# A change to a kernel

A Trainium2 kernel in raw Bass. Each change is traced through the code before it is run; then its result is given, and at the end why.

## The inputs

The reference program's inputs, by name, type and shape:

~~~text
x: float32 [12500, 128]
src: int32 [412500]
dst: int32 [412500]
edge_attr_64: float32 [412500, 64]
edge_weight: float32 [412500]
L0_gnn_W_msg_w: float32 [128, 192]
L0_gnn_W_msg_b: float32 [128]
L0_gnn_W_msg2_w: float32 [128, 128]
L0_gnn_W_msg2_b: float32 [128]
L0_gnn_W_apply_w: float32 [128, 256]
L0_gnn_W_apply_b: float32 [128]
L1_gnn_W_self: float32 [128, 128]
L1_gnn_b_self: float32 [128]
L1_gnn_W_nb: float32 [128, 128]
L1_gnn_b_nb: float32 [128]
L1_gnn_gamma: float32 [128]
L1_gnn_beta: float32 [128]
~~~

## The kernel

This version passes the check below. Parts that the changes do not touch are left out, as marked.

~~~python
import concourse.bass as bass
from concourse import mybir
from contextlib import ExitStack
F32 = mybir.dt.float32
BF16 = mybir.dt.bfloat16
I32 = mybir.dt.int32
ALU = mybir.AluOpType
ACT = mybir.ActivationFunctionType
AX = mybir.AxisListType
ds = bass.ds
P = 128
N = 12500
E = 412500
DE = 64
G = 4
T = -(-E // (P * G)) * G
EP = T * P
NG = T // G
NBODY = NG // 8
NPOOL = -(-NG // 8)
NTF, NREST = divmod(N, P)
NBATCH = -(-(N + P) // (P * G))
NT = NBATCH * G
NP = NT * P
LEN = EP // P
PARTS = 8
BIG = 3.4028234e38
LN_EPS = 1e-5
NORM_EPS = 1e-9
FILLS = -(-T // 512)
WS = ["wn", "wa1", "w2", "wa2", "wself", "wnb"]
BS = ["b_msg", "b2", "b_apply", "b_self", "b_nb", "gamma", "beta"]
def gnn(nc, x, edge_t, src_ring, dst_halo, dst_tiles, tile_base, weight_flat, mats, we, rows, out):
    p_table = nc.dram_tensor("p_table", (NP, P), F32, kind="Internal").ap()
    h_table = nc.dram_tensor("h_table", (NP, P), F32, kind="Internal").ap()
    ht_rows = nc.dram_tensor("ht_rows", (NBATCH * P, G * P), F32, kind="Internal").ap()
    self_rows = nc.dram_tensor("self_rows", (NP, P), F32, kind="Internal").ap()
    coef_flat = [nc.dram_tensor(n, (EP,), F32, kind="Internal").ap() for n in ("inv_flat", "alpha_flat")]
    with ExitStack() as ctx:
        def sb(name, shape, dt=F32):
            return ctx.enter_context(nc.sbuf_tensor(name, shape, dt))
        def sem(name):
            return ctx.enter_context(nc.semaphore(name))
        acc = sb("acc", [P, NP])
        xq = sb("xq", [P, NT, P])
# ... lines 46 to 59 left out
        onec = sb("onec", [P, 1])
        zeroc = sb("zeroc", [P, 1])
        eps = sb("eps", [P, 1])
        stat6 = sb("stat6", [P, NT, 6])
        mean = sb("mean", [P, NT])
        var = sb("var", [P, NT])
        sc_a = sb("sc_a", [P, NT])
        sc_b = sb("sc_b", [P, NT])
        keep = sb("keep", [P, 4])
# ... lines 69 to 72 left out
        def bias_rows(n):
            return bias3[:, bias_at[n]:bias_at[n] + 1, :].to_broadcast([P, G, P])
        def over4(n):
            return brow[:, BS.index(n):BS.index(n) + 1, :].to_broadcast([P, G, P])
        def four(ap):
            return ap.rearrange("p (t f) -> p t f", f=P)
        def flat(ap):
            return ap.rearrange("p t f -> p (t f)")
        def tiles(ap):
            return [ap[:, t * P:(t + 1) * P] for t in range(G)]
        def batch(c):
            return ds(c * (G * P), G * P)
        def q_rows(c):
            return xq[:, ds(c * G, G), :]
        def q_tile(c, t):
            return flat(xq[:, ds(c * G + t, 1), :])
        def u_tile(c, t):
            return acc[:, ds(c * (G * P) + t * P, P)]
        def of_tile(arr, c, t):
            return arr[:, ds(c * G + t, 1)]
        def scan_arrays(room):
            halo = room[:, 0:LEN + 2].bitcast(I32)
            eq = room[:, 3 * LEN + 2:3 * LEN + 2 + (LEN + 2) // 2].bitcast(BF16)[:, 0:LEN + 1]
            return halo, room[:, 0:LEN], room[:, LEN + 2:2 * LEN + 2], room[:, 2 * LEN + 2:3 * LEN + 2], eq
        cnt_arrays = scan_arrays(acc)
        soft_arrays = scan_arrays(flat(xq[:, :, :]))
        place = [work[:, 512 * n:512 * n + 512] for n in range(10)]
        stage = four(work[:, 10 * 512:])
        wgt = work[:, 10 * 512:10 * 512 + LEN]
        ef_ring, m1t_sb, m2_sb = work[0:DE, 0:2048], place[6:8], place[8:10]
        ring4 = [rows_ring[:, 4 * n:4 * n + 4, :] for n in range(6)]
        normed0, ht0, p_out = ring4[0:2], [flat(r) for r in ring4[2:4]], [flat(r) for r in ring4[4:6]]
        rest, split = flat(rows_ring[:, 24:28, :]), flat(rows_ring[:, 28:30, :]).bitcast(BF16)
        ht_in, sums_in, h2_out = place[4], place[2:4], place[6:10]
        h2_in, h2t, self_out = place[8:10], place[0:2], place[4:6]
        squares, self_in, fin = place[6:8] + place[2:4], place[4:6] + place[8:10], place[0:2]
        banks = [ctx.enter_context(nc.psum_tensor(f"bank{i}", [P, G * P], F32)) for i in range(8)]
        ps_z, ps_m1t, ps_m2, ps_agg = banks[0:2], banks[2:4], banks[4:6], banks[6:8]
        ps_nb = banks[2:6]
        names = """weights_loaded counts_in_loaded soft_in_loaded tile_arrays_loaded pad_zeroed constants_made
            vector_order pool_order pool_turns vector_turns
            bias_ready var0_ready root0_ready normed0_ready normed0_turned ht0_ready p_in_psum p_ready
            ends_ready ends_turned ends_read carry_ready carry_turned carry_read
            less_max_ready exp_ready scalars_ready scalars_stored
            scalars_staged scalars_turned coef_filled sums_zeroed0 dloc_ready x_reloaded
            counts_made m1t_in_psum m1t_ready m2_in_psum m2_ready onehot0_ready sums0_in_psum sums0_added
            ht_loaded pre_in_psum pre_added x1_in_psum x1_added var1_ready root1_ready scale1_ready h2_ready sums_zeroed1
            h2_turned h2t_ready self_in_psum self_ready
            onehot1_ready sums1_in_psum sums1_added
            squares_ready norms_in_psum norm_root_ready nb_sums_copied nb_in_psum u_ready
            unit_arg_ready unit_root_ready var2_ready root2_ready centred_ready scaled_ready fin_ready""".split()
        S = {n: sem(n) for n in names}
        pair_names = "ht_stored p_stored h2_loaded self_stored out_stored edges_loaded idx0_loaded idx1_loaded"
        S2 = {n: [sem(f"{n}_{h}") for h in range(2)] for n in pair_names.split()}
        S2 |= {n: [sem(f"{n}_{h}") for h in range(4)] for n in ("h2_stored", "self_loaded")}
        s_x = [sem(f"x_loaded_{n}") for n in range(4)]
        s_rows = [[sem(f"rows{layer}_gathered_{k}") for k in range(8)] for layer in range(2)]
        s_idx = [S2["idx0_loaded"], S2["idx1_loaded"]]
        block = ctx.enter_context(nc.Block())
        def later(c, lag=1):
            return not isinstance(c, int) or c >= lag
        def each(eng, count, body):
            body(0)
            with eng.Fori(1, count) as c:
                body(c)
        def rounds(eng, body, slots, lag=0):
            for c in range(slots):
                body(c, c, 0)
            with eng.Fori(1, NBATCH // slots) as i:
                for h in range(slots):
                    body(slots * i + h, h, i)
            for c in range(NBATCH // slots * slots, NBATCH + lag):
                body(c, c % slots, c // slots)
        def pairs(eng, body, lag=0):
            rounds(eng, body, 2, lag)
        def used(slots, h):
            return (NBATCH - 1 - h) // slots + 1
        def has(c, lag=0):
            return not isinstance(c, int) or 0 <= c - lag < NBATCH
        def before(c, h, i):
            return c - 1, 1 - h, (i if h else i - 1)
        def bodies(eng, body, between=(), beside=None):
            between = dict(between)
            body(0)
            at = 1
            for stop in [*sorted(between), PRE]:
                if stop > at:
                    with eng.Fori(at, stop) as i:
                        body(i)
                at = stop
                if stop in between:
                    between[stop]()
            beside = beside or body
            beside(PRE)
            with eng.Fori(PRE + 1, PRE + NBATCH - 1) as i:
                beside(i)
            beside(PRE + NBATCH - 1)
            with eng.Fori(PRE + NBATCH, NBODY) as i:
                body(i)
            for i in range(NBODY, NPOOL + 1):
                body(i)
        def live(i, k, lag):
            return not isinstance(i, int) or 0 <= 8 * i + k - lag < NG
        class Order:
            def __init__(self, eng, s):
                self.eng, self.s, self.start, self.n = eng, s, 0, 0
            def link(self, ins):
                self.n += 1
                ins.then_inc(self.s, 1)
                self.eng.wait_ge(self.s, self.start + self.n)
            def rounds(self, body, slots):
                start = self.start + self.n
                def counted(c, h, i):
                    self.start, self.n = start + c, 0
                    body(c, h, i)
                    assert self.n == 1
                rounds(self.eng, counted, slots)
                self.start, self.n = start + NBATCH, 0
        CHUNKS1 = [range(0, 6), range(6, 12), range(12, 18), range(18, 23), range(23, NBATCH)]
        def columns(arr, chunk):
            return arr[:, chunk[0] * G:(chunk[-1] + 1) * G]
        STRIDE = 4
        at_step = [1 + STRIDE * (n + 1) for n in range(11)]
        PRE = at_step[-1] + 6
        parts = [0, 24, 48, 72, NTF]
        @block.sync
        def _(sp):
            def tiled(table, t0, t1):
                return table[t0 * P:t1 * P, :].rearrange("(t p) f -> p t f", p=P)
            def table_rows(table, c):
                return table[ds(c * (G * P), G * P), :].rearrange("(t p) f -> p t f", p=P)
            sp.dma_start(cnt_arrays[0], dst_halo).then_inc(S["counts_in_loaded"], 16)
            sp.dma_start(xq[:, 0:parts[1], :], tiled(x, 0, parts[1])).then_inc(s_x[0], 16)
            sp.dma_start(brow[:, :, :].rearrange("p k f -> p (k f)"), rows.partition_broadcast(P)).then_inc(S["weights_loaded"], 16)
            for n in range(1, 4):
                sp.dma_start(xq[:, parts[n]:parts[n + 1], :], tiled(x, parts[n], parts[n + 1])).then_inc(s_x[n], 16)
            sp.wait_ge(S["pad_zeroed"], 1)
            sp.dma_start(xq[0:NREST, NTF, :], x[NTF * P:N, :]).then_inc(s_x[3], 16)
            sp.dma_start(wmat[:, :, :], mats.rearrange("k p f -> p k f")).then_inc(S["weights_loaded"], 16)
            sp.dma_start(we_sb[:, :], we).then_inc(S["weights_loaded"], 16)
# ... lines 213 to 215 left out
            def store_p(c, h, i):
                if has(c):
                    sp.wait_ge(S["ht0_ready"], c + 1)
                    sp.dma_start(ht_rows[ds(c * P, P), :], ht0[h]).then_inc(S2["ht_stored"][h], 16)
                if has(c, 1):
                    c, h, i = before(c, h, i)
# ... lines 222 to 224 left out
            def store_scalars(n):
                sp.wait_ge(S["scalars_ready"], 1 + 2 * PARTS * n)
                tot = (cnt_arrays, soft_arrays)[n][3]
                sp.dma_start(coef_flat[n].rearrange("(p l) -> p l", p=P), tot).then_inc(S["scalars_stored"], 16)
# ... lines 229 to 233 left out
            def load_idx(layer, half, h, turn=None):
                for k in range(4) if turn is not None else ():
                    sp.wait_ge(s_rows[layer][4 * h + k], 64 * turn)
                sp.dma_start(idx[:, h, :], src_ring[ds(half, 1), :, :].rearrange("a p t -> (a p) t")).then_inc(s_idx[layer][h], 16)
# ... lines 238 to 264 left out
            def load_soft():
                sp.wait_ge(S["coef_filled"], FILLS)
                sp.dma_start(soft_arrays[0], dst_halo).then_inc(S["soft_in_loaded"], 16)
                sp.dma_start(wgt, weight_flat.rearrange("(p l) -> p l", p=P)).then_inc(S["soft_in_loaded"], 16)
# ... lines 269 to 293 left out
            def store_h2(c, h, i):
                sp.wait_ge(S["h2_ready"], c + 1)
                sp.dma_start(table_rows(h_table, c), four(h2_out[h])).then_inc(S2["h2_stored"][h], 16)
            rounds(sp, store_h2, 4)
            for h in range(4):
                sp.wait_ge(S2["h2_stored"][h], 16 * used(4, h))
            def beside1(c, h, i):
                if has(c):
                    if later(c, 2):
                        sp.wait_ge(S["h2_turned"], c - 1)
                    sp.dma_start(four(h2_in[h]), table_rows(h_table, c)).then_inc(S2["h2_loaded"][h], 16)
                if has(c, 2):
                    sp.wait_ge(S["self_ready"], c - 1)
                    sp.dma_start(table_rows(self_rows, c - 2), four(self_out[h])).then_inc(S2["self_stored"][h], 16)
                if later(c):
                    for half in range(2):
                        load_idx(1, 2 * c + half, half, c)
            pairs(sp, beside1, lag=2)
            with sp.Fori(NBATCH + 2, NPOOL) as i:
                for h in range(2):
                    load_idx(1, 2 * i + h, h, i)
            for h in range(2):
                sp.wait_ge(S2["self_stored"][h], 16 * used(2, h))
            def load_self(c, h, i):
                if later(c, 4):
                    sp.wait_ge(S["u_ready"], c - 3)
                sp.dma_start(four(self_in[h]), table_rows(self_rows, c)).then_inc(S2["self_loaded"][h], 16)
            rounds(sp, load_self, 4)
            def store_out(c, h, i):
                sp.wait_ge(S["fin_ready"], c + 1)
                if isinstance(c, int) and (c + 1) * G > NTF:
                    for t in range(c * G, NTF):
                        sp.dma_start(out[t * P:(t + 1) * P, :], four(fin[h])[:, t - c * G, :]).then_inc(S2["out_stored"][h], 16)
                    sp.dma_start(out[NTF * P:N, :], four(fin[h])[0:NREST, NTF - c * G, :]).then_inc(S2["out_stored"][h], 16)
                else:
                    sp.dma_start(table_rows(out, c), four(fin[h])).then_inc(S2["out_stored"][h], 16)
            pairs(sp, store_out)
            extra = NTF - NTF // G * G
            for h in range(2):
                sp.wait_ge(S2["out_stored"][h], 16 * (used(2, h) + (extra if (NBATCH - 1) % 2 == h else 0)))
        @block.gpsimd
        def _(pool):
            pool.memset(xq[:, NTF:NT, :], 0.0).then_inc(S["pad_zeroed"], 1)
            pool.memset(ident[:, :], 0.0).then_inc(S["pool_order"], 1)
            pool.iota(iota[:, :], [[1, P]], base=0, channel_multiplier=0,
                      allow_small_or_imprecise_dtypes=True).then_inc(S["constants_made"], 1)
            pool.memset(ones_b[:, :], 1.0).then_inc(S["constants_made"], 1)
            pool.memset(onec[:, :], 1.0).then_inc(S["constants_made"], 1)
            pool.memset(eps[:, :], LN_EPS).then_inc(S["constants_made"], 1)
            pool.memset(zeroc[:, :], 0.0).then_inc(S["constants_made"], 1)
            pool.wait_ge(S["pool_order"], 1)
            pool.affine_select(out=ident[:, :], in_=ident[:, :], compare_op=ALU.not_equal, fill=1.0,
                               base=0, pattern=[[-1, P]], channel_multiplier=1).then_inc(S["constants_made"], 1)
            def gather(layer, table, i):
                used = (S["m1t_in_psum"], S["sums1_in_psum"])[layer]
                for h in range(2):
                    pool.wait_ge(s_idx[layer][h], 16 * i + 16)
                    for k in range(4):
                        if later(i):
                            pool.wait_ge(used, 8 * i + 4 * h + k - 7)
                        if k == 0 or later(i):
                            pool.sem_inc(S["pool_turns"], 1)
                        if not live(i, 4 * h + k, 0):
                            break
                        for j in range(G):
                            pool.indirect_dma_start(
                                out=rows_ring[:, 16 * h + G * k + j, :], out_offset=None, in_=table[:, :],
                                in_offset=bass.IndirectOffsetOnAxis(ap=idx[:, h, G * k + j:G * k + j + 1], axis=0),
                            ).then_inc(s_rows[layer][4 * h + k], 16)
            pool.wait_ge(S["bias_ready"], 1)
            for h in range(2):
                pool.wait_ge(S2["p_stored"][h], 16 * used(2, h))
                pool.wait_ge(S2["ht_stored"][h], 16 * used(2, h))
            each(pool, NBODY, lambda i: gather(0, p_table, i))
            gather(0, p_table, NBODY)
            with pool.Fori(0, NBATCH) as c:
                pool.wait_ge(S["x1_in_psum"], c + 1)
                pool.sem_inc(S["pool_turns"], 1)
                pool.tensor_copy(acc[:, batch(c)], zeroc[:, :].to_broadcast([P, G * P])).then_inc(S["sums_zeroed1"], 1)
            for h in range(4):
                pool.wait_ge(S2["h2_stored"][h], 16 * used(4, h))
            each(pool, NBODY, lambda i: gather(1, h_table, i))
            gather(1, h_table, NBODY)
            with pool.Fori(0, NBATCH) as c:
                pool.wait_ge(S["centred_ready"], c + 1)
                pool.sem_inc(S["pool_turns"], 1)
                u4 = four(acc[:, batch(c)])
                pool.tensor_tensor(u4, u4, over4("gamma"), ALU.mult).then_inc(S["scaled_ready"], 1)
        @block.scalar
        def _(act):
            act.wait_ge(S["constants_made"], 6)
            act.wait_ge(S["var0_ready"], 1)
            act.activation(sc_a[:, :], var[:, :], ACT.Sqrt, bias=eps[:, :]).then_inc(S["root0_ready"], 1)
            def table_p(c, h, i):
                if has(c):
                    act.wait_ge(S["normed0_turned"], c + 1)
                    if later(c, 2):
                        act.wait_ge(S["p_in_psum"], c - 1)
                        act.wait_ge(S2["ht_stored"][h], 16 * i)
                    act.activation(ht0[h], ps_z[h][:, :], ACT.Relu).then_inc(S["ht0_ready"], 1)
                if has(c, 1):
                    c, h, i = before(c, h, i)
                    act.wait_ge(S["p_in_psum"], c + 1)
                    if later(c, 2):
                        act.wait_ge(S2["p_stored"][h], 16 * i)
                    act.activation(p_out[h], ps_m1t[h][:, :], ACT.Copy).then_inc(S["p_ready"], 1)
            pairs(act, table_p, lag=1)
            def fill(n):
                for q in range(FILLS):
                    act.wait_ge(S["scalars_turned"], n * FILLS + q + 1)
                    width = min(512, T - 512 * q)
                    act.activation(coef[:, 512 * q:512 * q + width], ps_m1t[q % 2][:, 0:width], ACT.Copy).then_inc(S["coef_filled"], 1)
            act.wait_ge(S["counts_made"], 1)
            at0, at1 = 2 * LEN + 2, 3 * LEN + 2
            for a, b_ in ((0, at0), (at1, NP)):
                act.activation(acc[:, a:b_], zeroc[:, :].to_broadcast([P, b_ - a]), ACT.Copy).then_inc(S["sums_zeroed0"], 1)
            act.wait_ge(S["dloc_ready"], 1)
            act.wait_ge(S["scalars_stored"], 16)
            act.activation(acc[:, at0:at1], zeroc[:, :].to_broadcast([P, at1 - at0]), ACT.Copy).then_inc(S["sums_zeroed0"], 1)
            fill(0)
            def layer0(i):
# ... lines 415 to 425 left out
                            act.wait_ge(S["sums0_in_psum"], g - 1)
                        act.activation(m2_sb[slot], ps_m2[slot][:, :], ACT.Relu).then_inc(S["m2_ready"], 1)
            def exponentials():
                act.wait_ge(S["less_max_ready"], PARTS)
                act.activation(wgt, wgt, ACT.Exp).then_inc(S["exp_ready"], 1)
            bodies(act, layer0, {at_step[4]: exponentials})
            def copy_sums(copied, read):
                def body(c, h, i):
                    if later(c, 2):
                        act.wait_ge(read, c - 1)
                    act.activation(sums_in[h], acc[:, batch(c)], ACT.Copy).then_inc(copied, 1)
                pairs(act, body)
            fill(1)
            def scaled_rows(dst, src, c, func):
                for t in range(G):
                    at = c * G + t
                    ins = act.activation(dst(t), src(t), func, bias=mean[:, at:at + 1], scale=sc_a[:, at:at + 1])
                return ins
            for n, chunk in enumerate(CHUNKS1):
                act.wait_ge(S["var1_ready"], n + 1)
                act.activation(columns(sc_a, chunk), columns(var, chunk), ACT.Sqrt, bias=eps[:, :], scale=1.0 / P).then_inc(S["root1_ready"], 1)
                act.wait_ge(S["scale1_ready"], n + 1)
                for c in chunk:
                    h = c % 4
                    if c >= 4:
                        act.wait_ge(S2["h2_stored"][h], 16 * (c // 4))
                    scaled_rows(lambda t: four(h2_out[h])[:, t, :], lambda t: xq[:, c * G + t, :], c, ACT.Relu).then_inc(S["h2_ready"], 1)
            def self_part(c, h, i):
                act.wait_ge(S["h2_turned"], c + 1)
                if later(c, 2):
                    act.wait_ge(S["self_in_psum"], c - 1)
                act.activation(h2t[h], ps_m1t[h][:, :], ACT.Copy).then_inc(S["h2t_ready"], 1)
                act.wait_ge(S["self_in_psum"], c + 1)
                if later(c, 2):
                    act.wait_ge(S2["self_stored"][h], 16 * i)
                act.activation(self_out[h], ps_m2[h][:, :], ACT.Copy).then_inc(S["self_ready"], 1)
            pairs(act, self_part)
            act.wait_ge(S["sums1_added"], T)
            def norms(c, h, i):
                if later(c, 4):
                    act.wait_ge(S["norms_in_psum"], c - 3)
                act.activation(squares[h], acc[:, batch(c)], ACT.Square).then_inc(S["squares_ready"], 1)
            rounds(act, norms, 4)
            act.wait_ge(S["norms_in_psum"], NBATCH)
            act.activation(sc_a[:, :], ps_z[0][:, 0:NT], ACT.Sqrt).then_inc(S["norm_root_ready"], 1)
            copy_sums(S["nb_sums_copied"], S["nb_in_psum"])
            act.wait_ge(S["unit_arg_ready"], 1)
            act.activation(sc_b[:, :], sc_b[:, :], ACT.Sqrt).then_inc(S["unit_root_ready"], 1)
            act.wait_ge(S["var2_ready"], 1)
            act.activation(sc_a[:, :], sc_a[:, :], ACT.Sqrt, bias=eps[:, :]).then_inc(S["root2_ready"], 1)
        @block.vector
        def _(dve):
            order = Order(dve, S["vector_order"])
            link = order.link
            def row_stats(src, c):
                dve.sem_inc(S["vector_turns"], 1)
                for t in range(G):
                    ins = dve.bn_stats(flat(stat6[:, ds(c * G + t, 1), :]), src(c, t))
                return ins
            def mean_and_var():
                me, se, mo, so = (stat6[:, :, n] for n in (1, 2, 4, 5))
                link(dve.tensor_tensor(mean[:, :], me, mo, ALU.subtract))
                link(dve.tensor_tensor(mean[:, :], mean[:, :], mean[:, :], ALU.mult))
                link(dve.scalar_tensor_tensor(var[:, :], mean[:, :], P / 4.0, se, ALU.mult, ALU.add))
                link(dve.tensor_tensor(var[:, :], var[:, :], so, ALU.add))
                link(dve.tensor_scalar(var[:, :], var[:, :], 1.0 / P, None, ALU.mult))
                link(dve.tensor_tensor(mean[:, :], me, mo, ALU.add))
                link(dve.tensor_scalar(mean[:, :], mean[:, :], 0.5, None, ALU.mult))
            def normalise(dst, src, c, scale):
                for t in range(G):
                    ins = dve.tensor_scalar(dst(t), src(c, t), of_tile(mean, c, t), of_tile(scale, c, t), ALU.subtract, ALU.mult)
                return ins
# ... lines 498 to 500 left out
            def cuts(n):
                return [(i * LEN // n, (i + 1) * LEN // n) for i in range(n)]
# ... lines 503 to 535 left out
            def forward(arrays, mask, data, op0, op1, initial, n):
                carried_scan(arrays[2], mask, data, op0, op1, initial, False, n)
# ... lines 538 to 591 left out
            def less_max():
                for a, z in cuts(PARTS):
                    dve.tensor_tensor(wgt[:, a:z], wgt[:, a:z], tot[:, a:z], ALU.subtract).then_inc(S["less_max_ready"], 1)
            def forward_sums():
                dve.wait_ge(S["exp_ready"], 1)
                forward(soft_arrays, same_before, wgt, ALU.mult, ALU.add, 0.0, PARTS)
# ... lines 598 to 601 left out
            def clear_last_tiles():
                dve.wait_ge(S["scalars_stored"], 32)
                dve.memset(xq[:, NTF:NT, :], 0.0).then_inc(S["pad_zeroed"], 1)
# ... lines 605 to 635 left out
            def layer0(i):
                for k in range(8):
                    sums_and_onehots(i, k, 2, 0, S["sums0_in_psum"], S["sums0_added"], S["onehot0_ready"])
# ... lines 639 to 647 left out
            def raw_stats(n, chunk):
                me, se, mo, so = (stat6[:, chunk[0] * G:(chunk[-1] + 1) * G, j] for j in (1, 2, 4, 5))
                mu, v = columns(mean, chunk), columns(var, chunk)
                link(dve.tensor_tensor(mu, me, mo, ALU.subtract))
                link(dve.scalar_tensor_tensor(v, mu, P / 4.0, mu, ALU.mult, ALU.mult))
                link(dve.tensor_tensor(v, v, se, ALU.add))
                return mu, v, me, mo, so
# ... lines 655 to 664 left out
            for n, chunk in enumerate(CHUNKS1):
# ... lines 666 to 675 left out
                link(dve.tensor_tensor(mu, me, mo, ALU.add))
                dve.tensor_tensor(v, v, so, ALU.add).then_inc(S["var1_ready"], 1)
            x1_scale(n, chunk)
            def layer1(i):
                for k in range(8):
                    sums_and_onehots(i, k, 2, 0, S["sums1_in_psum"], S["sums1_added"], S["onehot1_ready"])
# ... lines 682 to 684 left out
            def beside1(i):
                layer1(i)
                dve.tensor_tensor(q_rows(i), q_rows(i), over4("beta"), ALU.add)
            each(dve, NBATCH, beside1)
            with dve.Fori(NBATCH, NBODY) as i:
                layer1(i)
            for i in range(NBODY, NPOOL + 1):
                layer1(i)
            dve.wait_ge(S["norm_root_ready"], 1)
            link(dve.tensor_scalar(sc_a[:, :], sc_a[:, :], NORM_EPS, None, ALU.add))
            link(dve.reciprocal(sc_a[:, :], sc_a[:, :]))
            def u_rows(c, h, i):
                if has(c):
                    dve.wait_ge(S["nb_in_psum"], c + 1)
                    dve.wait_ge(S2["self_loaded"][h], 16 * i + 16)
                for t in range(G) if has(c) else ():
                    ins = dve.scalar_tensor_tensor(u_tile(c, t), ps_nb[h][:, t * P:(t + 1) * P], of_tile(sc_a, c, t),
                                                   four(self_in[h])[:, t, :], ALU.mult, ALU.add)
                if has(c):
                    ins.then_inc(S["u_ready"], 1)
                if has(c, 1):
                    dve.wait_ge(S["u_ready"], c)
                    row_stats(u_tile, c - 1)
            rounds(dve, u_rows, 4, lag=1)
            link(dve.memset(keep[:, 2:3], 0.0))
            mean_and_var()
            link(dve.tensor_tensor(sc_b[:, :], mean[:, :], mean[:, :], ALU.mult))
            link(dve.tensor_tensor(sc_b[:, :], sc_b[:, :], var[:, :], ALU.add))
            dve.tensor_scalar(sc_b[:, :], sc_b[:, :], P / 4.0, None, ALU.mult).then_inc(S["unit_arg_ready"], 1)
            dve.wait_ge(S["unit_root_ready"], 1)
            link(dve.tensor_scalar(sc_b[:, :], sc_b[:, :], NORM_EPS, None, ALU.add))
            link(dve.reciprocal(sc_b[:, :], sc_b[:, :]))
            link(dve.tensor_scalar(sc_b[:, :], sc_b[:, :], 0.5, None, ALU.mult))
            link(dve.tensor_tensor(sc_a[:, :], sc_b[:, :], sc_b[:, :], ALU.mult))
            dve.tensor_tensor(sc_a[:, :], sc_a[:, :], var[:, :], ALU.mult).then_inc(S["var2_ready"], 1)
            dve.wait_ge(S["root2_ready"], 1)
            link(dve.reciprocal(sc_a[:, :], sc_a[:, :]))
            link(dve.tensor_tensor(sc_a[:, :], sc_a[:, :], sc_b[:, :], ALU.mult))
            def last(c, h, i):
                if has(c):
                    normalise(lambda t: u_tile(c, t), u_tile, c, sc_a).then_inc(S["centred_ready"], 1)
                if has(c, 2):
                    dve.wait_ge(S["scaled_ready"], c - 1)
                    if later(c, 4):
                        dve.wait_ge(S2["out_stored"][h], 16 * (i - 1))
                    dve.tensor_tensor(four(fin[h]), four(acc[:, batch(c - 2)]), q_rows(c - 2), ALU.add).then_inc(S["fin_ready"], 1)
            last(0, 0, 0)
            last(1, 1, 0)
            last(2, 0, 1)
            last(3, 1, 1)
            with dve.Fori(2, NBATCH // 2) as i:
                for h in range(2):
                    last(2 * i + h, h, i)
            for c in range(NBATCH // 2 * 2, NBATCH + 2):
                last(c, c % 2, c // 2)
        @block.tensor
        def _(pe):
            def turn(dst, src):
                for d, s in zip(tiles(dst), src):
                    ins = pe.transpose(d, s, ident[:, :])
                return ins
            def products(dst, pairs_of, bias=None):
                if bias is not None:
                    pe.matmul(four(dst), ones_b[:, :], bias_rows(bias), start=True, stop=False)
                for t in range(G):
                    for n, (left, right) in enumerate(pairs_of):
                        ins = pe.matmul(tiles(dst)[t], left[t], right[t] if isinstance(right, list) else right,
                                        start=bias is None and n == 0,
                                        stop=n == len(pairs_of) - 1 and (bias is None or t == G - 1))
                return ins
            def carry(n, back):
                pe.wait_ge(S["ends_ready"], n)
                pe.matmul(ps_z[0][0:1, 0:P], keep[:, 2:3], ident[:, :], start=True, stop=True)
                pe.matmul(ps_z[0][0:1, P:2 * P], keep[:, back:back + 1], ident[:, :], start=True, stop=True).then_inc(S["ends_turned"], 1)
                pe.wait_ge(S["carry_ready"], n)
                at = (3 if back else 2) * P
                pe.matmul(ps_z[1][:, 0:1], rowk[0:1, at:at + P], onec[0:1, 0:1], start=True, stop=True).then_inc(S["carry_turned"], 1)
                pe.wait_ge(S["ends_read"], n)
                pe.wait_ge(S["carry_read"], n)
# ... lines 764 to 781 left out
            def fill(n):
                pe.wait_ge(S["scalars_staged"], 32 * n + 32)
                for q in range(FILLS):
                    if n * FILLS + q > 1:
                        pe.wait_ge(S["coef_filled"], n * FILLS + q - 1)
                    for j in range(4 * q, min(4 * q + 4, T // P + 1)):
                        h = min(P, T - j * P)
                        ins = pe.transpose(ps_m1t[q % 2][:, (j % 4) * P:(j % 4) * P + h], stage[0:h, j, :], ident[0:h, 0:h])
                    ins.then_inc(S["scalars_turned"], 1)
# ... lines 791 to 830 left out
            for c in range(NBATCH):
                if c == 4:
                    fill(1)
                if c >= 2:
                    pe.wait_ge(S["x1_added"], c - 1)
                products(ps_z[c % 2][:, :], [(tiles(acc[:, c * G * P:(c + 1) * G * P]), w["wa2"])]).then_inc(S["x1_in_psum"], 1)
            pe.wait_ge(S["coef_filled"], 2 * FILLS)
            def layer1(i):
                for k in range(8):
                    if live(i, k, 0):
                        g, slot = 8 * i + k, k % 2
                        pe.wait_ge(s_rows[1][k], 64 * i + 64)
                        pe.wait_ge(S["onehot1_ready"], g + 1)
                        if later(g, 2):
                            pe.wait_ge(S["sums1_added"], 4 * g - 4)
                        products(ps_agg[slot][:, :], [([rows_ring[:, G * k + j, :] for j in range(G)], tiles(onehot[:, slot, :]))]).then_inc(S["sums1_in_psum"], 1)
            def beside1(c, h, i):
                pe.wait_ge(S2["h2_loaded"][h], 16 * i + 16)
                if later(c, 2):
                    pe.wait_ge(S["h2t_ready"], c - 1)
                turn(ps_m1t[h][:, :], tiles(h2_in[h])).then_inc(S["h2_turned"], 1)
                layer1(c)
                pe.wait_ge(S["h2t_ready"], c + 1)
                if later(c, 2):
                    pe.wait_ge(S["self_ready"], c - 1)
                products(ps_m2[h][:, :], [(tiles(h2t[h]), w["wself"])], "b_sn").then_inc(S["self_in_psum"], 1)
            pairs(pe, beside1)
            with pe.Fori(NBATCH, NBODY) as i:
                layer1(i)
            layer1(NBODY)
            def norms(c, h, i):
                pe.wait_ge(S["squares_ready"], c + 1)
                for t in range(G):
                    ins = pe.matmul(ps_z[0][:, ds(c * G + t, 1)], squares[h][:, t * P:(t + 1) * P], onec[:, :], start=True, stop=True)
                ins.then_inc(S["norms_in_psum"], 1)
            rounds(pe, norms, 4)
            def neighbours(c, h, i):
                pe.wait_ge(S["nb_sums_copied"], c + 1)
                if later(c, 4):
                    pe.wait_ge(S["u_ready"], c - 3)
                products(ps_nb[h][:, :], [(tiles(sums_in[h % 2]), w["wnb"])]).then_inc(S["nb_in_psum"], 1)
            rounds(pe, neighbours, 4)
_ARGS = ["x", "edge_t", "src_ring", "dst_halo", "dst_tiles", "tile_base", "weight_flat", "mats", "we", "rows"]
def kernel(x, src, dst, edge_attr_64, edge_weight, L0_gnn_W_msg_w, L0_gnn_W_msg_b, L0_gnn_W_msg2_w, L0_gnn_W_msg2_b,
           L0_gnn_W_apply_w, L0_gnn_W_apply_b, L1_gnn_W_self, L1_gnn_b_self, L1_gnn_W_nb, L1_gnn_b_nb, L1_gnn_gamma,
           L1_gnn_beta):
    import numpy as np
    import concourse.bacc as bacc
    from concourse.bass_utils import run_bass_kernel_spmd as run
    c = np.ascontiguousarray
    pad = EP - E
    dst_pad = np.pad(np.asarray(dst), (0, pad), constant_values=N)
    src_pad = np.pad(np.asarray(src), (0, pad))
    ends = np.pad(dst_pad, 1, constant_values=-1)
    edges = np.pad(np.asarray(edge_attr_64), ((0, pad), (0, 0)))
    wm, wa = np.asarray(L0_gnn_W_msg_w), np.asarray(L0_gnn_W_apply_w)
    arrays = {
        "x": c(x),
        "edge_t": c(edges.reshape(EP // 1024, 1024, DE).transpose(0, 2, 1)),
        "src_ring": c(np.pad(src_pad, (0, NPOOL * 32 * P - EP)).reshape(NPOOL * 2, 16, P).transpose(0, 2, 1)),
        "dst_halo": np.stack([ends[p * LEN:p * LEN + LEN + 2] for p in range(P)]),
        "dst_tiles": c(dst_pad.reshape(T, P).T),
        "tile_base": c(dst_pad.reshape(T, P)[:, 0]),
        "weight_flat": np.pad(np.asarray(edge_weight), (0, pad)),
        "mats": np.stack([wm[:, :P].T, wa[:, :P].T, np.asarray(L0_gnn_W_msg2_w).T, wa[:, P:].T,
                          np.asarray(L1_gnn_W_self), np.asarray(L1_gnn_W_nb)]),
        "we": c(wm[:, P:].T),
        "rows": np.concatenate([np.asarray(v) for v in (L0_gnn_W_msg_b, L0_gnn_W_msg2_b, L0_gnn_W_apply_b, L1_gnn_b_self,
                                                        L1_gnn_b_nb, L1_gnn_gamma, L1_gnn_beta)]),
    }
    nc = bacc.Bacc("TRN2", target_bir_lowering=False, num_devices=1)
    ins = [nc.dram_tensor(f"in_{n}", arrays[n].shape, mybir.dt.from_np(arrays[n].dtype), kind="ExternalInput").ap() for n in _ARGS]
    out = nc.dram_tensor("rows_out", (N, P), F32, kind="ExternalOutput").ap()
    gnn(nc, *ins, out)
    r = run(nc, [{f"in_{n}": arrays[n] for n in _ARGS}], core_ids=[0])
    return r.results[0]["rows_out"]
~~~

## The check

Each version is built for the chip and then run in the instruction-level simulator with its race detector on. The run must end, and the outputs must be finite and agree with the reference within bounds. A version can fail by a data race, a semaphore race, a deadlock, NaN or inf, wrong values, a read of memory that it has not written, or a refusal by the build. The simulator fills memory that was never written with NaN and refuses most reads of bytes that still belong to an earlier tile. The race detector takes semaphore waits and drains, with what follows from them, as order. Queue order serves between TensorE's matmuls and transposes, except in the row-tile case below; on another engine it does not order a compute instruction's write after an earlier compute instruction's read, whatever the distance. It also counts as data races, when nothing orders them, two engines on one PSUM bank and 32-partition quadrant, reads included; two matmuls from different row tiles of one tiling mode into one bank and quadrant; and two Pool instructions in which different Q7 cores both read or both write the same 16 partitions, the cores being counted from each operand's start partition. A wait on an engine's compute instruction covers its earlier compute instructions. Most reads of SBUF or PSUM bytes last written under another tensor's name are refused, padding included.

## Change 1, to the kernel above

~~~diff
--- before.py
+++ after.py
@@ -103,9 +103,10 @@
         ring4 = [rows_ring[:, 4 * n:4 * n + 4, :] for n in range(6)]
         normed0, ht0, p_out = ring4[0:2], [flat(r) for r in ring4[2:4]], [flat(r) for r in ring4[4:6]]
         rest, split = flat(rows_ring[:, 24:28, :]), flat(rows_ring[:, 28:30, :]).bitcast(BF16)
-        ht_in, sums_in, h2_out = place[4], place[2:4], place[6:10]
+        ht_in, h2_out = place[4], place[6:10]
         h2_in, h2t, self_out = place[8:10], place[0:2], place[4:6]
-        squares, self_in, fin = place[6:8] + place[2:4], place[4:6] + place[8:10], place[0:2]
+        squares, self_in = place[6:8] + place[2:4], place[4:6] + place[8:10]
+        fin = [flat(r) for r in ring4[0:4]]
         banks = [ctx.enter_context(nc.psum_tensor(f"bank{i}", [P, G * P], F32)) for i in range(8)]
         ps_z, ps_m1t, ps_m2, ps_agg = banks[0:2], banks[2:4], banks[4:6], banks[6:8]
         ps_nb = banks[2:6]
@@ -119,12 +120,12 @@
             ht_loaded pre_in_psum pre_added x1_in_psum x1_added var1_ready root1_ready scale1_ready h2_ready sums_zeroed1
             h2_turned h2t_ready self_in_psum self_ready
             onehot1_ready sums1_in_psum sums1_added
-            squares_ready norms_in_psum norm_root_ready nb_sums_copied nb_in_psum u_ready
-            unit_arg_ready unit_root_ready var2_ready root2_ready centred_ready scaled_ready fin_ready""".split()
+            squares_ready norms_in_psum norm_root_ready nb_in_psum u_ready
+            unit_arg_ready unit_root_ready var2_ready root2_ready scale2_ready centred_ready scaled_ready fin_ready""".split()
         S = {n: sem(n) for n in names}
-        pair_names = "ht_stored p_stored h2_loaded self_stored out_stored edges_loaded idx0_loaded idx1_loaded"
+        pair_names = "ht_stored p_stored h2_loaded self_stored edges_loaded idx0_loaded idx1_loaded"
         S2 = {n: [sem(f"{n}_{h}") for h in range(2)] for n in pair_names.split()}
-        S2 |= {n: [sem(f"{n}_{h}") for h in range(4)] for n in ("h2_stored", "self_loaded")}
+        S2 |= {n: [sem(f"{n}_{h}") for h in range(4)] for n in ("h2_stored", "self_loaded", "out_stored")}
         s_x = [sem(f"x_loaded_{n}") for n in range(4)]
         s_rows = [[sem(f"rows{layer}_gathered_{k}") for k in range(8)] for layer in range(2)]
         s_idx = [S2["idx0_loaded"], S2["idx1_loaded"]]
@@ -189,6 +190,7 @@
                 rounds(self.eng, counted, slots)
                 self.start, self.n = start + NBATCH, 0
         CHUNKS1 = [range(0, 6), range(6, 12), range(12, 18), range(18, 23), range(23, NBATCH)]
+        CHUNKS2 = [range(0, 5), range(5, 11), range(11, 17), range(17, 22), range(22, NBATCH)]
         def columns(arr, chunk):
             return arr[:, chunk[0] * G:(chunk[-1] + 1) * G]
         STRIDE = 4
@@ -319,18 +321,19 @@
                     sp.wait_ge(S["u_ready"], c - 3)
                 sp.dma_start(four(self_in[h]), table_rows(self_rows, c)).then_inc(S2["self_loaded"][h], 16)
             rounds(sp, load_self, 4)
-            def store_out(c, h, i):
+            stored = [0] * 4
+            for c in range(NBATCH):
+                h = c % 4
                 sp.wait_ge(S["fin_ready"], c + 1)
-                if isinstance(c, int) and (c + 1) * G > NTF:
-                    for t in range(c * G, NTF):
-                        sp.dma_start(out[t * P:(t + 1) * P, :], four(fin[h])[:, t - c * G, :]).then_inc(S2["out_stored"][h], 16)
+                whole = range(c * G, min(NTF, (c + 1) * G))
+                sp.dma_start(out[whole[0] * P:(whole[-1] + 1) * P, :].rearrange("(t p) f -> p t f", p=P),
+                             four(fin[h])[:, 0:len(whole), :]).then_inc(S2["out_stored"][h], 16)
+                stored[h] += 1
+                if len(whole) < G:
                     sp.dma_start(out[NTF * P:N, :], four(fin[h])[0:NREST, NTF - c * G, :]).then_inc(S2["out_stored"][h], 16)
-                else:
-                    sp.dma_start(table_rows(out, c), four(fin[h])).then_inc(S2["out_stored"][h], 16)
-            pairs(sp, store_out)
-            extra = NTF - NTF // G * G
-            for h in range(2):
-                sp.wait_ge(S2["out_stored"][h], 16 * (used(2, h) + (extra if (NBATCH - 1) % 2 == h else 0)))
+                    stored[h] += 1
+            for h in range(4):
+                sp.wait_ge(S2["out_stored"][h], 16 * stored[h])
         @block.gpsimd
         def _(pool):
             pool.memset(xq[:, NTF:NT, :], 0.0).then_inc(S["pad_zeroed"], 1)
@@ -374,10 +377,9 @@
                 pool.wait_ge(S2["h2_stored"][h], 16 * used(4, h))
             each(pool, NBODY, lambda i: gather(1, h_table, i))
             gather(1, h_table, NBODY)
-            with pool.Fori(0, NBATCH) as c:
+            for c in range(NBATCH):
                 pool.wait_ge(S["centred_ready"], c + 1)
-                pool.sem_inc(S["pool_turns"], 1)
-                u4 = four(acc[:, batch(c)])
+                u4 = four(acc[:, c * G * P:(c + 1) * G * P])
                 pool.tensor_tensor(u4, u4, over4("gamma"), ALU.mult).then_inc(S["scaled_ready"], 1)
         @block.scalar
         def _(act):
@@ -429,12 +431,6 @@
                 act.wait_ge(S["less_max_ready"], PARTS)
                 act.activation(wgt, wgt, ACT.Exp).then_inc(S["exp_ready"], 1)
             bodies(act, layer0, {at_step[4]: exponentials})
-            def copy_sums(copied, read):
-                def body(c, h, i):
-                    if later(c, 2):
-                        act.wait_ge(read, c - 1)
-                    act.activation(sums_in[h], acc[:, batch(c)], ACT.Copy).then_inc(copied, 1)
-                pairs(act, body)
             fill(1)
             def scaled_rows(dst, src, c, func):
                 for t in range(G):
@@ -461,18 +457,30 @@
                 act.activation(self_out[h], ps_m2[h][:, :], ACT.Copy).then_inc(S["self_ready"], 1)
             pairs(act, self_part)
             act.wait_ge(S["sums1_added"], T)
-            def norms(c, h, i):
-                if later(c, 4):
-                    act.wait_ge(S["norms_in_psum"], c - 3)
-                act.activation(squares[h], acc[:, batch(c)], ACT.Square).then_inc(S["squares_ready"], 1)
-            rounds(act, norms, 4)
-            act.wait_ge(S["norms_in_psum"], NBATCH)
-            act.activation(sc_a[:, :], ps_z[0][:, 0:NT], ACT.Sqrt).then_inc(S["norm_root_ready"], 1)
-            copy_sums(S["nb_sums_copied"], S["nb_in_psum"])
-            act.wait_ge(S["unit_arg_ready"], 1)
-            act.activation(sc_b[:, :], sc_b[:, :], ACT.Sqrt).then_inc(S["unit_root_ready"], 1)
-            act.wait_ge(S["var2_ready"], 1)
-            act.activation(sc_a[:, :], sc_a[:, :], ACT.Sqrt, bias=eps[:, :]).then_inc(S["root2_ready"], 1)
+            def squared(chunk):
+                for c in chunk:
+                    if c >= 4:
+                        act.wait_ge(S["norms_in_psum"], c - 3)
+                    act.activation(squares[c % 4], acc[:, c * G * P:(c + 1) * G * P], ACT.Square).then_inc(S["squares_ready"], 1)
+            def norm_roots(n, chunk):
+                act.wait_ge(S["norms_in_psum"], chunk[-1] + 1)
+                act.activation(columns(sc_a, chunk), columns(ps_z[0], chunk), ACT.Sqrt).then_inc(S["norm_root_ready"], 1)
+            squared(CHUNKS2[0])
+            norm_roots(0, CHUNKS2[0])
+            for n, chunk in enumerate(CHUNKS2):
+                after = CHUNKS2[n + 1] if n + 1 < len(CHUNKS2) else ()
+                if after:
+                    squared(after)
+                    norm_roots(n + 1, after)
+                act.wait_ge(S["unit_arg_ready"], n + 1)
+                act.activation(columns(sc_b, chunk), columns(sc_b, chunk), ACT.Sqrt).then_inc(S["unit_root_ready"], 1)
+                act.wait_ge(S["var2_ready"], n + 1)
+                act.activation(columns(var, chunk), columns(var, chunk), ACT.Sqrt, bias=eps[:, :]).then_inc(S["root2_ready"], 1)
+                act.wait_ge(S["scale2_ready"], n + 1)
+                for c in chunk:
+                    def rows(t):
+                        return acc[:, (c * G + t) * P:(c * G + t + 1) * P]
+                    scaled_rows(rows, rows, c, ACT.Identity).then_inc(S["centred_ready"], 1)
         @block.vector
         def _(dve):
             order = Order(dve, S["vector_order"])
@@ -690,53 +698,80 @@
                 layer1(i)
             for i in range(NBODY, NPOOL + 1):
                 layer1(i)
-            dve.wait_ge(S["norm_root_ready"], 1)
-            link(dve.tensor_scalar(sc_a[:, :], sc_a[:, :], NORM_EPS, None, ALU.add))
-            link(dve.reciprocal(sc_a[:, :], sc_a[:, :]))
-            def u_rows(c, h, i):
-                if has(c):
-                    dve.wait_ge(S["nb_in_psum"], c + 1)
-                    dve.wait_ge(S2["self_loaded"][h], 16 * i + 16)
-                for t in range(G) if has(c) else ():
-                    ins = dve.scalar_tensor_tensor(u_tile(c, t), ps_nb[h][:, t * P:(t + 1) * P], of_tile(sc_a, c, t),
+            def invert_norms(n, chunk):
+                rn = columns(sc_a, chunk)
+                dve.wait_ge(S["norm_root_ready"], n + 1)
+                link(dve.tensor_scalar(rn, rn, NORM_EPS, None, ALU.add))
+                link(dve.reciprocal(rn, rn))
+            def u_rows(c):
+                h = c % 4
+                dve.wait_ge(S["nb_in_psum"], c + 1)
+                dve.wait_ge(S2["self_loaded"][h], 16 * (c // 4) + 16)
+                for t in range(G):
+                    at = c * G + t
+                    ins = dve.scalar_tensor_tensor(acc[:, at * P:(at + 1) * P], ps_nb[h][:, t * P:(t + 1) * P], sc_a[:, at:at + 1],
                                                    four(self_in[h])[:, t, :], ALU.mult, ALU.add)
-                if has(c):
-                    ins.then_inc(S["u_ready"], 1)
-                if has(c, 1):
-                    dve.wait_ge(S["u_ready"], c)
-                    row_stats(u_tile, c - 1)
-            rounds(dve, u_rows, 4, lag=1)
-            link(dve.memset(keep[:, 2:3], 0.0))
-            mean_and_var()
-            link(dve.tensor_tensor(sc_b[:, :], mean[:, :], mean[:, :], ALU.mult))
-            link(dve.tensor_tensor(sc_b[:, :], sc_b[:, :], var[:, :], ALU.add))
-            dve.tensor_scalar(sc_b[:, :], sc_b[:, :], P / 4.0, None, ALU.mult).then_inc(S["unit_arg_ready"], 1)
-            dve.wait_ge(S["unit_root_ready"], 1)
-            link(dve.tensor_scalar(sc_b[:, :], sc_b[:, :], NORM_EPS, None, ALU.add))
-            link(dve.reciprocal(sc_b[:, :], sc_b[:, :]))
-            link(dve.tensor_scalar(sc_b[:, :], sc_b[:, :], 0.5, None, ALU.mult))
-            link(dve.tensor_tensor(sc_a[:, :], sc_b[:, :], sc_b[:, :], ALU.mult))
-            dve.tensor_tensor(sc_a[:, :], sc_a[:, :], var[:, :], ALU.mult).then_inc(S["var2_ready"], 1)
-            dve.wait_ge(S["root2_ready"], 1)
-            link(dve.reciprocal(sc_a[:, :], sc_a[:, :]))
-            link(dve.tensor_tensor(sc_a[:, :], sc_a[:, :], sc_b[:, :], ALU.mult))
-            def last(c, h, i):
-                if has(c):
-                    normalise(lambda t: u_tile(c, t), u_tile, c, sc_a).then_inc(S["centred_ready"], 1)
-                if has(c, 2):
-                    dve.wait_ge(S["scaled_ready"], c - 1)
-                    if later(c, 4):
-                        dve.wait_ge(S2["out_stored"][h], 16 * (i - 1))
-                    dve.tensor_tensor(four(fin[h]), four(acc[:, batch(c - 2)]), q_rows(c - 2), ALU.add).then_inc(S["fin_ready"], 1)
-            last(0, 0, 0)
-            last(1, 1, 0)
-            last(2, 0, 1)
-            last(3, 1, 1)
-            with dve.Fori(2, NBATCH // 2) as i:
-                for h in range(2):
-                    last(2 * i + h, h, i)
-            for c in range(NBATCH // 2 * 2, NBATCH + 2):
-                last(c, c % 2, c // 2)
+                ins.then_inc(S["u_ready"], 1)
+            def u_stats(c):
+                dve.wait_ge(S["u_ready"], c + 1)
+                for t in range(G):
+                    at = c * G + t
+                    ins = dve.bn_stats(stat6[:, at, :], acc[:, at * P:(at + 1) * P])
+                return ins
+            def unit_arg(n, chunk):
+                mu, v, me, mo, so = raw_stats(n, chunk)
+                k = columns(sc_b, chunk)
+                link(dve.tensor_tensor(mu, me, mo, ALU.add))
+                link(dve.tensor_tensor(v, v, so, ALU.add))
+                link(dve.tensor_scalar(v, v, 1.0 / P, None, ALU.mult))
+                link(dve.scalar_tensor_tensor(k, mu, 0.25, mu, ALU.mult, ALU.mult))
+                link(dve.tensor_tensor(k, k, v, ALU.add))
+                dve.tensor_scalar(k, k, P / 4.0, None, ALU.mult).then_inc(S["unit_arg_ready"], 1)
+            def unit_scale(n, chunk):
+                k, v, s = columns(sc_b, chunk), columns(var, chunk), columns(sc_a, chunk)
+                dve.wait_ge(S["unit_root_ready"], n + 1)
+                link(dve.tensor_scalar(k, k, NORM_EPS, None, ALU.add))
+                link(dve.reciprocal(k, k))
+                link(dve.tensor_scalar(k, k, 0.5, None, ALU.mult))
+                link(dve.tensor_tensor(s, k, k, ALU.mult))
+                dve.tensor_tensor(v, v, s, ALU.mult).then_inc(S["var2_ready"], 1)
+            def last_scale(n, chunk):
+                k, v, s, mu = (columns(a, chunk) for a in (sc_b, var, sc_a, mean))
+                dve.wait_ge(S["root2_ready"], n + 1)
+                link(dve.reciprocal(v, v))
+                link(dve.tensor_tensor(s, v, k, ALU.mult))
+                dve.scalar_tensor_tensor(mu, mu, -0.5, s, ALU.mult, ALU.mult).then_inc(S["scale2_ready"], 1)
+            def finish(c):
+                dve.wait_ge(S["scaled_ready"], c + 1)
+                if c >= 4:
+                    dve.wait_ge(S2["out_stored"][c % 4], 16 * (c // 4))
+                dve.tensor_tensor(four(fin[c % 4]), four(acc[:, c * G * P:(c + 1) * G * P]), xq[:, c * G:c * G + G, :], ALU.add).then_inc(S["fin_ready"], 1)
+            finished = 0
+            invert_norms(0, CHUNKS2[0])
+            u_rows(0)
+            for n, chunk in enumerate(CHUNKS2):
+                for m, c in enumerate(chunk):
+                    if c + 1 < NBATCH:
+                        if c == chunk[-1]:
+                            invert_norms(n + 1, CHUNKS2[n + 1])
+                        u_rows(c + 1)
+                    ins = u_stats(c)
+                    if n and m == 0:
+                        unit_scale(n - 1, CHUNKS2[n - 1])
+                    if n and m == 1:
+                        last_scale(n - 1, CHUNKS2[n - 1])
+                    if n > 1 and finished < CHUNKS2[n - 1][0]:
+                        finish(finished)
+                        finished += 1
+                link(ins)
+                unit_arg(n, chunk)
+            while finished < CHUNKS2[n - 1][0]:
+                finish(finished)
+                finished += 1
+            unit_scale(n, chunk)
+            last_scale(n, chunk)
+            for c in range(finished, NBATCH):
+                finish(c)
         @block.tensor
         def _(pe):
             def turn(dst, src):
@@ -858,18 +893,25 @@
             with pe.Fori(NBATCH, NBODY) as i:
                 layer1(i)
             layer1(NBODY)
-            def norms(c, h, i):
+            pe.wait_ge(S["sums1_added"], T)
+            def norms(c):
                 pe.wait_ge(S["squares_ready"], c + 1)
                 for t in range(G):
-                    ins = pe.matmul(ps_z[0][:, ds(c * G + t, 1)], squares[h][:, t * P:(t + 1) * P], onec[:, :], start=True, stop=True)
+                    at = c * G + t
+                    ins = pe.matmul(ps_z[0][:, at:at + 1], squares[c % 4][:, t * P:(t + 1) * P], onec[:, :], start=True, stop=True)
                 ins.then_inc(S["norms_in_psum"], 1)
-            rounds(pe, norms, 4)
-            def neighbours(c, h, i):
-                pe.wait_ge(S["nb_sums_copied"], c + 1)
-                if later(c, 4):
+            def neighbours(c):
+                if c >= 4:
                     pe.wait_ge(S["u_ready"], c - 3)
-                products(ps_nb[h][:, :], [(tiles(sums_in[h % 2]), w["wnb"])]).then_inc(S["nb_in_psum"], 1)
-            rounds(pe, neighbours, 4)
+                products(ps_nb[c % 4][:, :], [(tiles(acc[:, c * G * P:(c + 1) * G * P]), w["wnb"])]).then_inc(S["nb_in_psum"], 1)
+            for c in CHUNKS2[0]:
+                norms(c)
+            for n, chunk in enumerate(CHUNKS2):
+                after = CHUNKS2[n + 1] if n + 1 < len(CHUNKS2) else ()
+                for m, c in enumerate(chunk):
+                    neighbours(c)
+                    for later_c in after[m:m + 1] if m + 1 < len(chunk) else after[m:]:
+                        norms(later_c)
 _ARGS = ["x", "edge_t", "src_ring", "dst_halo", "dst_tiles", "tile_base", "weight_flat", "mats", "we", "rows"]
 def kernel(x, src, dst, edge_attr_64, edge_weight, L0_gnn_W_msg_w, L0_gnn_W_msg_b, L0_gnn_W_msg2_w, L0_gnn_W_msg2_b,
            L0_gnn_W_apply_w, L0_gnn_W_apply_b, L1_gnn_W_self, L1_gnn_b_self, L1_gnn_W_nb, L1_gnn_b_nb, L1_gnn_gamma,
~~~

### Trace

1. The diff, hunk by hunk.
- `sums_in` goes; `fin` becomes `[flat(r) for r in ring4[0:4]]`, which is `rows_ring` slots 0 to 15.
- Semaphores: `nb_sums_copied` goes, `scale2_ready` comes, and `out_stored` grows from two entries to four.
- `CHUNKS2` splits the 25 batches as 0-4, 5-10, 11-16, 17-21, 22-24.
- sync: the output stores are unrolled over four `fin` slots and still follow `rounds(sp, load_self, 4)`.
- gpsimd: the gamma multiply is unrolled.
- scalar: the sum copies go; squares, norm roots, unit roots, variance roots and the centring (`ACT.Identity`, in place in `acc`) run by chunk.
- vector: the final phase is pipelined by chunk, with `finish` mixed among `u_rows` and `u_stats`.
- tensor: a wait on `sums1_added` is added; `norms` and `neighbours` are interleaved; `neighbours` reads `acc` directly.

2. Constants. NTF = 97 and NREST = 84. NBATCH = ceil(12628/512) = 25, NT = 100, T = 3224, NG = 806, NBODY = 100, NPOOL = 101.

3. Does `fin` overwrite rows that are still in use? The last gathers cover groups 800 to 805. PE waits `s_rows[1][k]` for each and then reads the rows, and its completions are `sums1_in_psum`. PE's new `pe.wait_ge(S["sums1_added"], T)` sits after all its layer1 matmuls. `finish` on DVE runs after `nb_in_psum`, an increment of a later PE instruction, and a wait on it covers the earlier PE reads. The gather writes were complete before those reads. The slots are free, and `fin` is a view under the same tensor name.

4. Do ACT and PE meet in bank 0? `norm_roots(0)` reads columns 0:20 of `ps_z[0]` after `norms_in_psum` reaches 5. PE next writes that bank in `norms(5)`, which waits `squares_ready` >= 6. ACT issues square 5 after `norm_roots(0)`, and a wait on it covers the earlier read. For chunk 1, the root waits 11 norms, and `norms(11)` needs square 11, issued after that root. The last root waits 25 norms, and no norm follows. The PSUM page of the Trainium skill warns that reads count as collisions in one bank and quadrant; here `pe.wait_ge(S["squares_ready"], c + 1)` separates them.

5. Are the other banks and `acc` ordered? `neighbours(0)` writes bank 2, last read by ACT in `self_part`, before square 0; `norms(0)` waited for that square. `neighbours(4)` reuses bank 2 after `u_ready` >= 1. `u_rows(c)` overwrites `acc` batch c after `nb_in_psum` >= c + 1. That covers PE's read, and also ACT's square read, because `norms(c)` precedes `neighbours(c)` and waited on it.

6. Are the small arrays ordered on DVE? `u_stats(c)` waits `u_ready` >= c + 1, so its reads of `acc` follow the writes. `link(ins)` closes a chunk before `unit_arg` reads `stat6`. `unit_scale` overwrites the chunk's `sc_a` columns after the `u_rows` that read them, since `u_stats` waited for those. `raw_stats` is printed in full and links each of its steps. The bias is -0.5·(me+mo)·s with scale s, which is the centring wanted, as me+mo is twice the mean.

7. Does the start of the pipeline advance? At c = 4, DVE calls `invert_norms(1)`, needing two norm roots. ACT's second needs norms 0 to 10; PE reaches `norms(10)` after `neighbours(4)`, needing `u_ready` >= 1, which `u_rows(0)` supplied. At c = 5, `unit_scale(0)` needs ACT's unit root, which follows `unit_arg(0)`. At c = 6, `last_scale(0)` gives `scale2_ready` 1. At c = 10, `invert_norms(2)` needs norms to 16; PE gets there through `neighbours(10)`, which needs `u_ready` >= 7, already reached. Chunk 1 closes.

8. Chunk 2, with `finish`. The condition is `if n > 1 and finished < CHUNKS2[n - 1][0]`; at n = 2 the bound is CHUNKS2[1][0] = 5. Each trip first does `u_rows(c + 1)`:
- c = 11: `u_rows(12)`, then `finish(0)`.
- c = 12: `u_rows(13)`, `finish(1)`.
- c = 13: `u_rows(14)`, `finish(2)`.
- c = 14: `u_rows(15)`, `finish(3)`.
- c = 15: `u_rows(16)`, `finish(4)`.
`finish(0)` to `finish(3)` wait only `scaled_ready`, up to 4. That comes from Pool after ACT's centring of chunk 0, whose `scale2_ready` was given at c = 6.

9. What does `finish(4)` wait for? `if c >= 4: dve.wait_ge(S2["out_stored"][c % 4], 16 * (c // 4))` gives `out_stored[0]` >= 16. Only the SP store of batch 0 supplies that. At this point `u_ready` is 17, from `u_rows(0)` to `u_rows(16)`; the next increment comes from `u_rows(17)` in trip c = 16, behind `finish(4)` on the same engine.

10. Can SP have issued that store? Its stream runs `rounds(sp, load_self, 4)` to the end before `for c in range(NBATCH):` with the stores. `load_self` waits `sp.wait_ge(S["u_ready"], c - 3)` for c >= 4. With `u_ready` at 17, c = 20 passes (needs 17). The trip i = 5, h = 1 is c = 21 and needs 18. SP stands there, with no store issued. Reaching the stores would need `u_ready` >= 21, for c = 24.

11. Could another engine free either side? `u_ready` is incremented only in `u_rows` on DVE, and `out_stored` only by the SP stores. DVE waits for the store of batch 0; SP waits for `u_rows(17)`. The wait precedes the next `u_rows` in DVE's stream, and an engine does not pass its own wait. The cycle holds on every schedule. The old code did not meet it, because its `last` ran only after all `u_rows` trips.

12. Remaining places. `out_stored` counts: the last batch, c = 24, has one whole tile (96) plus the 84-row remainder, two increments in slot 0, and `stored` counts both. Pool's unrolled multiply uses the same SBUF operands as before. The bodies of `sums_and_onehots`, `x1_scale` and `x1_sum` are partly left out; the cycle does not involve them.

13. Weighing. The bank-0 sharing, the reuse of `rows_ring` and the in-place work in `acc` all close. The fault is the circular wait: DVE at `finish(4)` on `out_stored[0]` >= 16, SP at `load_self` c = 21 on `u_ready` >= 18. It depends on no timing, and nothing traced fails before it. The forecast is a deadlock in the final phase.

Verdict before the run: it deadlocks (chance of passing: 3 in 100).

### Result

The version deadlocked.

~~~text
DeadlockException: Deadlock detected!
simulate(): machine quiescent with 64 timeline(s) still parked — deadlock:
  core 0 I-1627: parked on SemWait { wait: SyncWait { sync_type: semaphore, id: 169, ant_name: Some("centred_ready"), wait_mode: sem_ge_imm, wait_value: Some(1), wait_reg: None }, receive_overhead_ns: 35 }
  core 0 I-16588: parked on SemWait { wait: SyncWait { sync_type: semaphore, id: 162, ant_name: Some("nb_in_psum"), wait_mode: sem_ge_imm, wait_value: Some(7), wait_reg: None }, receive_overhead_ns: 11 }
  core 0 I-20461: parked on SemWait { wait: SyncWait { sync_type: semaphore, id: 159, ant_name: Some("squares_ready"), wait_mode: sem_ge_imm, wait_value: Some(12), wait_reg: None }, receive_overhead_ns: 29 }
[cut]
~~~

## Trying a fix

Among the parked waits are DVE's `nb_in_psum` >= 7 in `u_rows(6)` and PE's `squares_ready` >= 12 in `norms(11)`. PE runs `neighbours(5)`, then `norms(11)`, then `neighbours(6)`. Square 11 follows ACT's centring of chunk 0. That needs `scale2_ready` from `last_scale(0)` in trip c = 6, behind `u_rows(6)` of trip c = 5. Step 7 missed this cycle; the new interleaving sets it off. From chunk 1 on, a chunk's first three `neighbours` must precede the next chunk's norms, since `last_scale` follows `u_rows` of its third batch. Shifting the norms by two places keeps the pipeline. The cycle of steps 9 and 10 remains behind it: store 0 stands after every `load_self`, while `finish(4)` precedes `u_rows(17)`. Loads and stores must interleave too.

~~~diff
--- before.py
+++ after.py
@@ -321,7 +321,6 @@
                     sp.wait_ge(S["u_ready"], c - 3)
                 sp.dma_start(four(self_in[h]), table_rows(self_rows, c)).then_inc(S2["self_loaded"][h], 16)
-            rounds(sp, load_self, 4)
             stored = [0] * 4
-            for c in range(NBATCH):
+            def store_out(c):
                 h = c % 4
                 sp.wait_ge(S["fin_ready"], c + 1)
@@ -333,4 +332,10 @@
                     sp.dma_start(out[NTF * P:N, :], four(fin[h])[0:NREST, NTF - c * G, :]).then_inc(S2["out_stored"][h], 16)
                     stored[h] += 1
+            for c in range(NBATCH):
+                load_self(c, c % 4, c // 4)
+                if c >= 16:
+                    store_out(c - 16)
+            for c in range(NBATCH - 16, NBATCH):
+                store_out(c)
             for h in range(4):
                 sp.wait_ge(S2["out_stored"][h], 16 * stored[h])
@@ -911,5 +916,5 @@
                 for m, c in enumerate(chunk):
                     neighbours(c)
-                    for later_c in after[m:m + 1] if m + 1 < len(chunk) else after[m:]:
+                    for later_c in after[max(m - 2, 0):max(m - 1, 0)] if m + 1 < len(chunk) else after[m - 2:]:
                         norms(later_c)
 _ARGS = ["x", "edge_t", "src_ring", "dst_halo", "dst_tiles", "tile_base", "weight_flat", "mats", "we", "rows"]
~~~

`neighbours(7)` now precedes `norms(11)`, so DVE reaches `last_scale(0)`; later chunks repeat this. SP issues store k after load k + 16. Load k + 16 needs `u_rows(k + 12)`, which precedes `finish(k)`, and `finish(k)` precedes `u_rows(k + 17)`, so neither stream holds the other. Every norm still runs once and before its own `neighbours`, which keeps the order on `acc` and bank 0. The risk is a race in the chunked phase that the deadlock hid; none shows in the printed lines. Chance of passing: 86 in 100.

The patched version passed the check.

The pass confirms that the two changes together remove the deadlock, and that no race or wrong value showed behind it. It tests neither change alone, so the sync cycle rests on the count; the patched version was not run on a chip. The patch cures the fault. It keeps the change's chunks, but also holds `norms(5)` back until after `neighbours(2)`, which chunk 0 does not need.

## Why change 1 failed

The rule comes from the code: an engine does not pass its own unmet wait, so look-ahead work placed in its stream holds back everything behind it. In the kernel before the change, all `norms` ran before any `neighbours`, and ACT squared every batch before the scale factors were wanted, so no norm depended on a later product.

The second cycle has the same rule: a store that frees a `fin` slot may not stand behind a load that needs a `u_rows` placed after the `finish` that waits for that store. The old `last` ran after all `u_rows`.

The Trainium skill's page on hangs names unsatisfiable semaphore waits as a usual cause, so a chip would hang too (not run).

The trace in hindsight. The outcome was right by a wrong cause: steps 8 to 11 decided it with a real but later cycle, which the failing run never reached. Step 7 is false: at c = 6 "`last_scale(0)` gives `scale2_ready` 1" is not reached, and its "which needs `u_ready` >= 7, already reached" is false too, since `u_ready` stops at 6, from `u_rows(0)` to `u_rows(5)`. "Chunk 1 closes" falls with it, and so do step 8's "whose `scale2_ready` was given at c = 6" and step 13's "nothing traced fails before it". Step 13 also names the wait in `finish(4)` as the fault, and step 11 has DVE and SP standing at that pair of waits; in this run DVE stood at `u_rows(6)`, before any `finish`. The counts of steps 9 and 10 (`u_ready` 17, a wait for 18 at c = 21) recount correctly once the first cycle is gone. No deciding step rested on left-out lines.

To carry over. When a change interleaves look-ahead work for the next chunk with the current chunk across several engines, follow each new wait back through every earlier instruction on the producing engine, including a call such as `u_rows(c + 1)` that a trip makes before its named work.
